# A change to a kernel

A Trainium2 kernel in raw Bass. Each change is traced through the code before it is run; then its result is given, and at the end why.

## The inputs

From the reference program:

~~~python
kernel_name = 'mk_decoder_preln_d1_seqx_r4_1d4873'
~~~

The reference program's inputs, by name, type and shape:

~~~text
x: float32 [8, 256, 256]
ctx_1024: float32 [8, 256, 256]
L0_attn_W_K: float32 [256, 256]
L0_attn_W_V: float32 [256, 256]
L0_attn_W1: float32 [64, 256]
L0_attn_W2: float32 [256, 64]
L0_attn_m1: float32 [64, 256]
L0_attn_m2: float32 [256, 64]
L0_xattn_Wq: float32 [256, 256]
L0_xattn_bq: float32 [256]
L0_xattn_Wk: float32 [256, 256]
L0_xattn_bk: float32 [256]
L0_xattn_Wv: float32 [256, 256]
L0_xattn_bv: float32 [256]
L0_ffn_Wqkv: float32 [6, 256, 3072]
L0_ffn_q_scale: float32 [6, 64]
L0_ffn_k_scale: float32 [6, 64]
L0_ffn_Wo: float32 [6, 1024, 256]
L0_ffn_ln_g: float32 [6, 256]
L0_ffn_ln_b: float32 [6, 256]
L0_ffn_W1: float32 [6, 256, 1364]
L0_ffn_b1: float32 [6, 1364]
L0_ffn_W2: float32 [6, 682, 256]
L0_ffn_b2: float32 [6, 256]
~~~

## The kernel

This version passes the check below. Parts that the changes do not touch are left out, as marked.

~~~python
import concourse.bass as bass
from concourse import mybir
from contextlib import ExitStack
FP32 = mybir.dt.float32
FP32R = mybir.dt.float32r
ALU = mybir.AluOpType
ACT = mybir.ActivationFunctionType
AXIS_X = mybir.AxisListType.X
P = 128
BATCH, TOKENS, DIM = 8, 256, 256
TILES = TOKENS // P
HALVES = DIM // P
MEMORY = 64
DEPTH, HEADS, HEAD_DIM, WINDOW = 6, 16, 64, 64
INNER = HEADS * HEAD_DIM
FFN = int(DIM * 4 * 2 / 3)
FFN_TILES = (FFN + P - 1) // P
FFN_REST = FFN - (FFN_TILES - 1) * P
# ... lines 19 to 23 left out
PAIRS = HEADS // 2
GROUPS = 2
GROUP_HEADS = HEADS // GROUPS
GROUP = GROUP_HEADS * HEAD_DIM
W1_COLS = 2 * FFN + FFN_TILES * P - FFN
BAND = TILES * P
# ... lines 30 to 32 left out
WIDE_FILLS = 7
WEIGHT_PIECES = (6, 6, 4, 3, 3, 3)
# ... lines 35 to 40 stand in the diff
    2: [("unit", 1, 3), ("rotate", 1, 2), ("turn", 1, 0)],
    3: [("rotate", 1, 3), ("project_out", 0), ("turn", 1, 1)],
# ... lines 43 to 49 left out
    11: [("value", 0), ("rotate", 0, 3), ("turn", 0, 1), ("unit", 0, 4), ("low", 0)],
    12: [("value", 1), ("down", 0), ("turn", 0, 2), ("low", 1)],
    13: [("value", 2), ("down", 1), ("turn", 0, 3), ("low", 2)],
# ... lines 53 to 64 stand in the diff
for _tick in range(HEADS):
    for _item in SCHEDULE[_tick]:
# ... lines 67 to 69 left out
def wait(eng, semaphore, value):
    if not isinstance(value, int) or value > 0:
        eng.wait_ge(semaphore, value)
def wait_apart(eng, semaphore, value, passed):
    eng.wait_ge(semaphore, value)
# ... lines 75 to 85 stand in the diff
        if isinstance(self.n, int) and HEADS * self.n + t - lag < 0:
            return None
        if not self.attend and t >= lag:
            return None
        return HEADS * self.n + t - lag
    def dense(self, t):
        for item in SCHEDULE[t]:
            kind = item[0]
            if kind in ("unit", "rotate", "turn"):
                if (self.late if item[1] else self.early):
                    yield item
            elif kind == "input":
                if self.early:
# ... lines 99 to 114 stand in the diff
                  switch="ffn", next_batch=1, ffn_batch=BATCH - 1))
    last = DEPTH - 1
    with eng.Fori(1, BATCH - 1) as b:
        slot(Slot(last * BATCH + b, last, next_batch=b + 1, ffn_batch=b - 1))
# ... lines 119 to 125 stand in the diff
        self.D = D
        self.qkv = two("w_qkv", [P, HALVES, 3, GROUPS, GROUP])
        self.out = two("w_out", [P, PAIRS, DIM])
        self.up = two("w_up", [P, HALVES, W1_COLS])
# ... lines 130 to 143 stand in the diff
        if blk < 2:
            return [[(s[:, k, c], self.qkv[0][:, k, c, blk, :], self.qkv[1][:, k, c, blk, :])] for k in range(HALVES) for c in range(3)]
        if blk == 2:
            return [[(s[:, k:k + 2], self.out[0][:, k:k + 2], self.out[1][:, k:k + 2])] for k in range(0, PAIRS, 2)]
        if blk < 5:
            pieces = []
            for a in range(0, FFN, 2 * P):
                b = min(a + 2 * P, FFN)
                at = FFN if blk == 3 else 0
                pieces.append([(s[:, :, a:b], self.up[0][:, :, at + a:at + b], self.up[1][:, :, at + a:at + b])])
            return pieces
# ... lines 155 to 188 stand in the diff
            return ctx.enter_context(nc.sbuf_tensor(name, shape, dt))
        def sem(name):
            return ctx.enter_context(nc.semaphore(name))
# ... lines 192 to 246 left out
        def _(sp):
            for k in range(QUAD):
                sp.dma_start(x[k][:], as_tiles(D["x"][k])).then_inc(x_in[0], 16)
            sp.dma_start(T["ident"][:], D["ident"]).then_inc(weights_in, 16)
            sp.dma_start(T["mask"][:], D["mask"]).then_inc(weights_in, 16)
            for dst, src in ((wk_mem, "mem_wk"), (w1t_mem, "mem_w1t"), (wq, "cross_wq"), (wk, "cross_wk"), (wv, "cross_wv")):
                sp.dma_start(dst[:], D[src].rearrange("(k p) n -> p k n", p=P)).then_inc(weights_in, 16)
            sp.dma_start(w2t_mem[:], D["mem_w2t"]).then_inc(weights_in, 16)
            sp.dma_start(bqk[:], D["cross_bqk"]).then_inc(weights_in, 16)
            sp.dma_start(bv[:], D["cross_bv"].broadcast_to([P, DIM])).then_inc(weights_in, 16)
            def load_context(k):
                sp.dma_start(ctxT[k % QUAD][:], D["ctxT"][k].rearrange("(k p) t -> p k t", p=P)).then_inc(ctx_in, 16)
            for k in range(QUAD):
                load_context(k)
# ... lines 261 to 273 stand in the diff
                    sp.dma_start(as_tiles(D["x2"][k]), x[k][:]).then_inc(x2_stored, 16)
                for j in range(QUAD):
                    k = i * QUAD + j
                    sp.wait_ge(normed, ln_index(i, 2, j) + 1)
                    sp.dma_start(as_tiles(D["y"][k]), y[j][:]).then_inc(y_stored, 16)
            sp.wait_ge(x2_stored, BATCH * 16)
            sp.wait_ge(y_stored, BATCH * 16)
# ... lines 281 to 355 left out
        def _(act):
            for i in range(QUADS):
                for j in range(QUAD):
# ... lines 359 to 365 stand in the diff
                for j in range(QUAD):
                    act.wait_ge(kv_ready, i * (2 * QUAD) + j + 1)
# ... lines 368 to 370 left out
                    last.then_inc(k_out, 1)
                for j in range(QUAD):
# ... lines 373 to 379 stand in the diff
                        act.wait_ge(y_stored, i * (16 * QUAD))
                    for m in range(HALVES):
                        last = act.activation(qT[j][:, m, :], bank[j][0][:, m, :], ACT.Identity, bias=bqk[:, m:m + 1])
                    last.then_inc(q_out, 1)
                for j in range(QUAD):
                    act.wait_ge(shift, i * QUAD + j + 1)
                    for t in range(TILES):
                        last = act.activation(pr[j][:, t, :], bank[j][1][:, t, :], ACT.Exp, bias=nb[j][:, t:t + 1],
# ... lines 388 to 394 stand in the diff
        @block.gpsimd
        def _(pool):
# ... lines 397 to 400 left out
            for i, s in LN_ORDER:
                for j in range(QUAD):
                    k = ln_index(i, s, j)
                    wait_apart(pool, moments, k + 1, passed)
                    pool.tensor_scalar(mv[j][:, :, 1], mv[j][:, :, 1], EPS, None, ALU.add).then_inc(pool_step, 1)
                    pool.wait_ge(pool_step, k + 2)
# ... lines 407 to 413 stand in the diff
            dve.tensor_copy(hidden_w[:], bank[0][1][:, :, 0:MEMORY]).then_inc(folded, 1)
# ... lines 415 to 434 left out
            for i in range(QUADS):
# ... lines 436 to 445 left out
                for j in range(QUAD):
# ... lines 447 to 450 left out
                    dve.tensor_scalar(nb[j][:], mx[j][:], -(DIM ** -0.5), None, ALU.mult).then_inc(shift, 1)
# ... lines 452 to 465 left out
def layers(nc, T, D, W):
    with ExitStack() as ctx:
        def sb(name, shape, dt=FP32):
            return ctx.enter_context(nc.sbuf_tensor(name, shape, dt))
        def sem(name):
            return ctx.enter_context(nc.semaphore(name))
        w_qkv, w_out, w_up, w_down = W.qkv, W.out, W.up, W.down
# ... lines 473 to 501 left out
        project = [ctx.enter_context(nc.psum_tensor(f"project{i}", [P, GROUP], FP32)) for i in range(2)]
        score = [ctx.enter_context(nc.psum_tensor(f"score{i}", [P, GROUP], FP32)) for i in range(2)]
        turned = ctx.enter_context(nc.psum_tensor("turned", [P, GROUP], FP32))
# ... lines 505 to 511 stand in the diff
        filled, act_read, dve_read = sem("filled"), sem("act_read"), sem("dve_read")
# ... lines 513 to 518 left out
        attn_projected, acc_read, shifted = sem("attn_projected"), sem("acc_read"), sem("shifted")
        ln_stated, ln_moments, ln_root, ln_done = sem("ln_stated"), sem("ln_moments"), sem("ln_root"), sem("ln_done")
        ln_floor = sem("ln_floor")
        wide_filled, wide_read = sem("wide_filled"), sem("wide_read")
        xn_high, xn_low = sem("xn_high"), sem("xn_low")
        h_high, h_low, h_used, res_ready = sem("h_high"), sem("h_low"), sem("h_used"), sem("res_ready")
# ... lines 525 to 532 left out
        def turn_fill(m, g, u):
# ... lines 534 to 544 stand in the diff
                wait(sp, parts_ready, layer * (BATCH * ROTATIONS))
                sp.dma_start(tables[:], D["rope"]).then_inc(tables_loaded, 16)
            def load_scales(layer):
                wait(sp, tables_built, layer)
                sp.dma_start(qk_scales[:], D["qk_scales"][layer].rearrange("(a b c) -> a b c", a=2, b=2).unsqueeze(0)
                             .broadcast_to([P, 2, 2, HEAD_DIM // 2])).then_inc(scales_loaded, 16)
            def load_mid(m, g):
                sp.wait_ge(act_read, unit_fill(m, g, 5))
                cols = slice(g * GROUP, (g + 1) * GROUP)
                sp.dma_start(v_mid[0:WINDOW, cols], v[WINDOW:P, 0, cols]).then_inc(mid_loaded, 16)
                sp.dma_start(v_mid[WINDOW:P, cols], v[0:WINDOW, 1, cols]).then_inc(mid_loaded, 16)
            def load_params(layer):
# ... lines 557 to 562 stand in the diff
                if s.early:
                    wait(sp, filled, n * FILLS + 2)
                    sp.dma_start(y_in[:], as_tiles(D["y"][s.next_batch])).then_inc(y_loaded, 16)
                if isinstance(n, int) and n == -1:
                    load_tables(0)
                    load_scales(0)
                    load_params(0)
# ... lines 570 to 575 stand in the diff
                    wait(sp, acc_read, f * 2 + 1 + 1)
                    if s.last:
                        sp.wait_ge(res_ready, f)
                    else:
                        wait(sp, xn_low, f + 1)
                    sp.dma_start(xn[1:SHIFT_WIDE + 1, :, P:DIM], res[0:SHIFT_WIDE, :, P:DIM]).then_inc(shifted, 16)
                    sp.dma_start(xn[SHIFT_WIDE + 1:P, :, P:DIM], res[SHIFT_WIDE:P - 1, :, P:DIM]).then_inc(shifted, 16)
                    sp.dma_start(xn[0:1, 1, P:DIM], res[P - 1:P, 0, P:DIM]).then_inc(shifted, 16)
# ... lines 584 to 610 stand in the diff
            PASSES = ((0, 0), (1, 0), (0, 1))
            def bank_free(x, m):
# ... lines 613 to 618 left out
                wait(pe, act_read, step * FILLS + y)
                if y <= DVE_READS:
                    wait(pe, dve_read, step * DVE_READS + y)
            def dense(s, item):
                n, kind = s.n, item[0]
# ... lines 624 to 632 left out
                elif kind == "unit":
                    g, u = item[1:]
# ... lines 635 to 641 stand in the diff
                    x = 2 + 10 * g + UNIT_AT[g][u]
# ... lines 643 to 648 left out
                elif kind == "turn":
# ... lines 650 to 655 left out
                    for p in range(4):
                        cols = slice(p * P, (p + 1) * P)
                        if u % 2:
                            last = pe.transpose(bank[:, cols], with_cos[:, u, cols], ident[:])
                        else:
                            pe.matmul(bank[:, cols], with_cos[:, u, cols], ident[:], start=True, stop=False, is_transpose=True)
                            last = pe.matmul(bank[:, cols], with_sin[:, u, cols], ident[:], start=False, stop=True, is_transpose=True)
                    last.then_inc(filled, 1)
# ... lines 664 to 670 stand in the diff
                        for a, w in PASSES:
                            last = pe.matmul(acc[:, t, :], oT[a][:, p, t * P:(t + 1) * P], w_out[w][:, p, :],
                                             start=(p == 0 and (a, w) == PASSES[0]), stop=(p == PAIRS - 1 and (a, w) == PASSES[-1]))
                    if t == TILES - 1:
                        last.then_inc(attn_projected, 1)
                elif kind == "norm_turn":
                    pe.wait_ge(ln_done, f + 1)
                    wait(pe, wide_read, f * WIDE_FILLS + 1)
# ... lines 679 to 681 left out
                    last.then_inc(wide_filled, 1)
                elif kind in ("gate", "value"):
# ... lines 684 to 691 stand in the diff
                        for h in range(HALVES):
                            for a, w in PASSES:
                                last = pe.matmul(wide[:, k, :], w_up[w][:, h, col:col + P], xnT[a][:, h, :],
                                                 start=(h == 0 and (a, w) == PASSES[0]), stop=(h == HALVES - 1 and (a, w) == PASSES[-1]))
                    last.then_inc(wide_filled, 1)
# ... lines 697 to 703 stand in the diff
                        j = 2 * i + k
                        rows = P if j < FFN_TILES - 1 else FFN_REST
# ... lines 706 to 710 left out
                    last.then_inc(h_used, 1)
            def pair_scores(s, t, H):
# ... lines 713 to 715 left out
                wait(pe, scores_masked, H)
                sides = [slice(HEAD_DIM * side, HEAD_DIM * side + HEAD_DIM) for side in range(2)]
                pe.sem_inc(passed, 1)
# ... lines 719 to 725 left out
            def turn_pair(t, H):
                pe.wait_ge(probs_scaled, H + 1)
                wait(pe, probsT_copied, H - 1)
# ... lines 729 to 733 left out
            def pair_mix(n, t, H, Q):
# ... lines 735 to 738 left out
                wait(pe, out_split, Q)
# ... lines 740 to 743 left out
                for o, cols, pT in sides:
                    pe.matmul(o[:, P:P + WINDOW], v_mid[:, cols], pT[:, P:P + WINDOW], start=True, stop=True)
                for o, cols, pT in sides:
# ... lines 747 to 752 stand in the diff
                        pair_scores(s, t, s.head(t, 0))
                    if t % 2 == 0 and s.head(t, 4) is not None:
                        pair_mix(s.n, (t - 4) % HEADS, s.head(t, 4), s.n * PAIRS + (t - 4) // 2)
                    if t % 2 == 1 and s.head(t, 2) is not None:
                        turn_pair((t - 2) % HEADS, s.head(t, 2))
                    for item in s.dense(t):
                        dense(s, item)
            pe.sem_inc(h_used, 1)
            run_slots(pe, slot)
        @block.scalar
        def _(act):
            def dense(s, item):
                n, kind = s.n, item[0]
                f = n - 1
                if kind == "input":
                    m = n + 1
                    for h in range(HALVES):
                        act.wait_ge(filled, m * FILLS + h + 1)
                        act.copy(xT[0][:, h, h:h + TOKENS], project[h][:, 0:TOKENS]).then_inc(act_read, 1)
                elif kind == "unit":
# ... lines 773 to 776 left out
                    if u < 4:
# ... lines 778 to 782 left out
                        act.copy(with_cos[:, u, :], bank[:]).then_inc(act_read, 1)
                    else:
                        wait(act, mixed, m * HEADS - HEADS + GROUP_HEADS * (g + 1) if not (isinstance(m, int) and m == 0) else 0)
                        act.copy(v[:, u - 4, g * GROUP:(g + 1) * GROUP], bank[:]).then_inc(act_read, 1)
                elif kind == "turn":
# ... lines 788 to 792 left out
                    dst = (kT if u % 2 else qT)[:, 4 * g:4 * g + 4, (u // 2) * P:(u // 2 + 1) * P]
                    act.copy(dst, bank[:].rearrange("p (a b) -> p a b", a=4)).then_inc(act_read, 1)
                elif kind == "norm_turn":
                    act.wait_ge(wide_filled, f * WIDE_FILLS + 1)
                    act.wait_ge(params_loaded, s.layer * 32 + 32)
                    at = 2 * FFN_TILES
# ... lines 799 to 804 left out
                elif kind == "gate":
                    i = item[1]
                    act.wait_ge(wide_filled, f * WIDE_FILLS + 2 + i)
                    if i == 0:
                        wait(act, h_low, f * 3 + 1)
# ... lines 810 to 814 left out
                elif kind == "value":
                    i = item[1]
                    act.wait_ge(wide_read, f * WIDE_FILLS + 5 + i + 1)
                    wait(act, h_used, f * 3 + i + 1)
                    if i < 2:
                        act.copy(hT[0][:], gates[:, 2 * i:2 * i + 2, :]).then_inc(h_high, 1)
                    else:
                        act.copy(hT[0][:, 0, :], gates[:, 4, :])
                        act.copy(hT[0][0:FFN_REST, 1, :], gates[0:FFN_REST, 5, :]).then_inc(h_high, 1)
            def slot(s):
                if isinstance(s.n, int) and s.n == -1:
                    act.wait_ge(cleared, 2)
                for t in range(HEADS):
                    H = s.head(t, 2)
                    if H is not None and t % 2 == 1:
                        act.wait_ge(probs_turned, H + 1)
                        wait(act, mixed, H - 1)
                        act.copy(probsT[:].rearrange("p a b -> p (a b)"), turned[:]).then_inc(probsT_copied, 2)
                    H = s.head(t, 4)
                    if H is not None and t % 2 == 0:
                        pair = ((t - 4) % HEADS) // 2
                        act.wait_ge(mixed, H + 2)
                        if pair == 0:
                            wait(act, attn_projected, s.n)
                        act.copy(oT[0][:, pair, :], mix[:, pair % 2, :]).then_inc(out_high, 1)
                    H = s.head(t, 0)
                    if H is not None:
                        act.wait_ge(scores_masked, H + 1)
                        for i in range(TILES):
                            cols = slice(i * P, (i + 1) * P)
                            last = act.activation(probs[:, t % 4, cols], probs[:, t % 4, cols], ACT.Exp,
                                                  bias=shift[:, t % 2, i:i + 1], scale=-1.0, accum_out=sums[:, t % 4, i:i + 1])
# ... lines 847 to 855 stand in the diff
            pool.memset(xn[0:1, 0, P:DIM], 0.0).then_inc(row_cleared, 1)
            for part in range(2):
                pool.memset(xT[part][:].bitcast(FP32), 0.0).then_inc(cleared, 1)
            def dense(s, item):
                n, kind = s.n, item[0]
                f = n - 1
                if kind == "rotate":
# ... lines 863 to 865 left out
                    if u % 2 == 0:
                        wait(pool, scores_masked, m * HEADS - HEADS + GROUP_HEADS * (g + 1) if not (isinstance(m, int) and m == 0) else 0)
# ... lines 868 to 884 left out
                elif kind == "norm_turn":
                    wait_apart(pool, xn_low, f + 1 + 1, passed)
                    if not s.last:
                        pool.memset(xn[0:1, 0, P:DIM], 0.0).then_inc(row_cleared, 1)
                    pool.wait_ge(params_loaded, s.layer * 32 + 32)
                    add = pool.tensor_tensor(res[:], res[:], b_down[:].unsqueeze(1).broadcast_to([P, TILES, DIM]), ALU.add)
                    if s.last:
                        add.then_inc(bias_added, 1)
                        pool.wait_ge(bias_added, s.ffn_batch + 1)
                        pool.wait_ge(x2_loaded, s.ffn_batch * 16 + 16)
                        add = pool.tensor_tensor(res[:], res[:], xn[:], ALU.add)
                        add.then_inc(x2_added, 1)
                        pool.wait_ge(x2_added, s.ffn_batch + 1)
                        pool.sem_inc(res_ready, 1)
                        pool.memset(xn[0:1, 0, P:DIM], 0.0).then_inc(row_cleared, 1)
                    else:
                        add.then_inc(res_ready, 1)
            def slot(s):
# ... lines 903 to 908 stand in the diff
            def build_tables(layer):
                dve.wait_ge(scales_loaded, layer * 16 + 16)
                dve.wait_ge(tables_loaded, layer * 16 + 16)
                for part in range(2):
                    scale = qk_scales[:, part].unsqueeze(1).broadcast_to([P, TILES, 2, HEAD_DIM // 2])
                    for k, sc in ((0, scale), (1, scale[:, :, ::-1, :])):
                        last = dve.tensor_tensor(tables[:, 2 * part + k].rearrange("p t (a b) -> p t a b", a=2),
                                                 tables[:, 2 * part + k].rearrange("p t (a b) -> p t a b", a=2), sc, ALU.mult)
                last.then_inc(tables_built, 1)
                dve.wait_ge(tables_built, layer + 1)
            def dense(s, item):
                n, kind = s.n, item[0]
                f = n - 1
                if kind == "input":
                    m = n + 1
                    for h in range(HALVES):
                        dve.wait_ge(act_read, m * FILLS + h + 1)
                        dve.tensor_tensor(xT[1][:, h, h:h + TOKENS], project[h][:, 0:TOKENS], xT[0][:, h, h:h + TOKENS].bitcast(FP32),
                                          ALU.subtract).then_inc(dve_read, 1)
                elif kind == "rotate":
# ... lines 929 to 935 left out
                    def table(k):
# ... lines 937 to 945 left out
                    dve.tensor_tensor(heads(with_cos[:, u, :]), heads(with_cos[:, u, :]), table(2 * c), ALU.mult).then_inc(parts_ready, 1)
# ... lines 947 to 984 left out
                elif kind == "low":
# ... lines 986 to 989 left out
                    else:
                        dve.tensor_tensor(hT[1][:, 0, :], gates[:, 4, :], hT[0][:, 0, :].bitcast(FP32), ALU.subtract)
                        dve.tensor_tensor(hT[1][0:FFN_REST, 1, :], gates[0:FFN_REST, 5, :], hT[0][0:FFN_REST, 1, :].bitcast(FP32),
                                          ALU.subtract).then_inc(h_low, 1)
                elif kind == "residual":
                    dve.wait_ge(h_used, f * 3 + 3 + 1)
                    dve.wait_ge(res_ready, f + 1)
                    dve.tensor_tensor(res[:], acc[:], res[:], ALU.add).then_inc(acc_read, 1)
            def slot(s):
                if isinstance(s.n, int) and s.n == -1:
                    build_tables(0)
                for t in range(HEADS):
                    h4 = (t - 1) % 4
                    before = s.head(t, 1)
                    if before is not None:
                        dve.wait_ge(exp_done, before + 1)
                        dve.reciprocal(inv_sums[:, h4, :], sums[:, h4, :]).then_inc(sums_inverted, 1)
                    H = s.head(t, 0)
                    if H is not None:
                        if t % GROUP_HEADS == 0:
                            dve.wait_ge(rotated, s.n * ROTATIONS + 4 * (t // GROUP_HEADS) + 4)
                        dve.wait_ge(scores_ready, H + 1)
                        wait(dve, probs_turned, H - 3)
                        dve.sem_inc(passed, 1)
                        for i, (a, b) in enumerate(((0, P), (P, BAND))):
                            last = dve.tensor_tensor_reduce(out=probs[:, t % 4, a:b], in0=score[t % 2][:, a:b], in1=mask[:, a:b],
                                                            scale=query_scale[:, i, t:t + 1], scalar=3e38, op0=ALU.add, op1=ALU.min,
                                                            accum_out=shift[:, t % 2, i:i + 1])
                        last.then_inc(scores_masked, 1)
                    if before is not None:
                        dve.wait_ge(sums_inverted, before + 1)
                        for i, (a, b) in enumerate(((0, P), (P, BAND))):
                            last = dve.tensor_scalar(probs[:, h4, a:b], probs[:, h4, a:b], inv_sums[:, h4, i:i + 1], None, ALU.mult)
                        last.then_inc(probs_scaled, 1)
                    if t % 2 == 0 and s.head(t, 4) is not None:
                        pair = ((t - 4) % HEADS) // 2
                        dve.wait_ge(out_high, s.n * PAIRS + (t - 4) // 2 + 1)
                        dve.tensor_tensor(oT[1][:, pair, :], mix[:, pair % 2, :], oT[0][:, pair, :].bitcast(FP32),
# ... lines 1028 to 1035 stand in the diff
                dve.sem_inc(semaphore, 1)
            run_slots(dve, slot)
def decoder_kernel(nc, D):
    with ExitStack() as ctx:
        T = {
            "ident": ctx.enter_context(nc.sbuf_tensor("ident", [P, P], FP32)),
            "mask": ctx.enter_context(nc.sbuf_tensor("mask", [P, BAND], FP32)),
            "half": ctx.enter_context(nc.sbuf_tensor("half", [P, GROUP_HEADS], FP32)),
        }
        W = Weights(nc, ctx, D)
# ... lines 1046 to 1068 left out
def kernel(**inputs):
# ... lines 1070 to 1072 left out
    a = {k: np.asarray(v) for k, v in inputs.items()}
    def columns(rows):
        tiles = (rows.shape[1] + P - 1) // P
# ... lines 1076 to 1081 stand in the diff
        "ctxT": a["ctx_1024"].transpose(0, 2, 1),
        "mem_wk": a["L0_attn_W_K"],
        "mem_w1t": a["L0_attn_W1"].T,
        "mem_w2t": a["L0_attn_W2"].T,
        "cross_wq": a["L0_xattn_Wq"],
        "cross_wk": a["L0_xattn_Wk"],
# ... lines 1088 to 1097 stand in the diff
        "qk_scales": np.concatenate([a["L0_ffn_q_scale"], a["L0_ffn_k_scale"]], axis=1),
    }
    arrays.update(shape_constants())
    arrays = {k: np.ascontiguousarray(v) for k, v in arrays.items()}
    nc = bacc.Bacc("TRN2", target_bir_lowering=False, num_devices=1)
# ... lines 1103 to 1108 stand in the diff
    r = run_bass_kernel_spmd(nc, [{f"in_{name}": v for name, v in arrays.items()}], core_ids=[0])
    return r.results[0]["out"]
~~~

## The check

Each version is built for the chip and then run in the instruction-level simulator with its race detector on. The run must end, and the outputs must be finite and agree with the reference within bounds. A version can fail by a data race, a semaphore race, a deadlock, NaN or inf, wrong values, a read of memory that it has not written, or a refusal by the build. The simulator fills memory that was never written with NaN and refuses most reads of bytes that still belong to an earlier tile. The race detector takes semaphore waits and drains, with what follows from them, as order. Queue order serves between TensorE's matmuls and transposes, except in the row-tile case below; on another engine it does not order a compute instruction's write after an earlier compute instruction's read, whatever the distance. It also counts as data races, when nothing orders them, two engines on one PSUM bank and 32-partition quadrant, reads included; two matmuls from different row tiles of one tiling mode into one bank and quadrant; and two Pool instructions in which different Q7 cores both read or both write the same 16 partitions, the cores being counted from each operand's start partition. A wait on an engine's compute instruction covers its earlier compute instructions. Most reads of SBUF or PSUM bytes last written under another tensor's name are refused, padding included.

## Change 1, to the kernel above

~~~diff
--- before.py
+++ after.py
@@ -35,6 +35,12 @@
 LAYER_PIECES = sum(WEIGHT_PIECES)
 PIECES_UPTO = [sum(WEIGHT_PIECES[:blk]) for blk in range(len(WEIGHT_PIECES) + 1)]
 WEIGHT_LOADS = (32, 64, 80, 112, 112, 144)
+LAYER_COLS = (HALVES * 3 * GROUP, HALVES * 3 * GROUP, PAIRS * DIM, HALVES * FFN, HALVES * FFN, FFN_TILES * DIM)
+COLS_UPTO = [sum(LAYER_COLS[:blk]) for blk in range(len(LAYER_COLS) + 1)]
+SLOT_CHUNKS, CHUNK_PIECES = 2, 2
+LAYER_CHUNKS = SLOT_CHUNKS * (BATCH - 2)
+CHUNK = COLS_UPTO[-1] // LAYER_CHUNKS
+PIECE = CHUNK // CHUNK_PIECES
 SCHEDULE = {
     0: [("unit", 1, 0)],
     1: [("rotate", 1, 0), ("unit", 1, 1), ("rotate", 1, 1), ("unit", 1, 2)],
@@ -53,12 +59,8 @@
     14: [("down", 2)],
     15: [("unit", 0, 5), ("residual",)],
 }
-SPLITS = {
-    "projections": {0: [(0, 0), (0, 1)], 3: [(0, 2), (0, 3)], 4: [(0, 4), (0, 5)],
-                    8: [(1, 0)], 9: [(1, 1)], 11: [(1, 2)], 12: [(1, 3)], 13: [(1, 4)], 14: [(1, 5)]},
-    "ffn": {7: [(2, 0), (2, 1)], 8: [(2, 2), (2, 3)], 11: [(3, 0), (3, 1)], 12: [(3, 2)], 13: [(4, 0), (4, 1)],
-            14: [(4, 2), (5, 0)], 15: [(5, 1), (5, 2)]},
-}
+SPLIT_HIGH = {3: [(0, 0), (0, 1)], 12: [(1, 0)], 13: [(1, 1)]}
+SPLIT_LOW = {4: [(0, 0), (0, 1)], 14: [(1, 0)], 15: [(1, 1)]}
 TABLES_TICK = 6
 SHIFT_WIDE = 112
 UNIT_AT, TRANSPOSE_AT = [{}, {}], [{}, {}]
@@ -75,11 +77,12 @@
     eng.sem_inc(passed, 1)
 class Slot:
     def __init__(self, n, layer=0, attend=True, ffn=True, late=True, early=True,
-                 late_layer=None, early_layer=None, switch=None, next_batch=None, ffn_batch=None):
+                 late_layer=None, early_layer=None, switch=None, next_batch=None, ffn_batch=None, chunk=None):
         self.n, self.layer, self.attend, self.ffn, self.late, self.early = n, layer, attend, ffn, late, early
         self.late_layer = layer if late_layer is None else late_layer
         self.early_layer = layer if early_layer is None else early_layer
         self.switch = switch
+        self.chunk = chunk
         self.last = isinstance(layer, int) and layer == DEPTH - 1
         self.next_batch, self.ffn_batch = next_batch, ffn_batch
     def head(self, t, lag):
@@ -99,16 +102,14 @@
                     yield item
             elif self.ffn:
                 yield item
-    def splits(self, t):
-        return SPLITS.get(self.switch, {}).get(t, [])
-def run_slots(eng, slot, before_layer=None):
+    def splits(self, table, t):
+        return table.get(t, []) if self.chunk is not None else []
+def run_slots(eng, slot):
     slot(Slot(-1, attend=False, ffn=False, late=False, next_batch=0))
     slot(Slot(0, ffn=False, next_batch=1))
     with eng.Fori(0, DEPTH - 1) as layer:
-        if before_layer:
-            before_layer(layer)
         with eng.Fori(1, BATCH - 1) as b:
-            slot(Slot(layer * BATCH + b, layer, next_batch=b + 1, ffn_batch=b - 1))
+            slot(Slot(layer * BATCH + b, layer, next_batch=b + 1, ffn_batch=b - 1, chunk=(b - 1) * SLOT_CHUNKS))
         slot(Slot(layer * BATCH + (BATCH - 1), layer, early_layer=layer + 1, switch="projections",
                   next_batch=0, ffn_batch=BATCH - 2))
         slot(Slot(layer * BATCH + BATCH, layer, late_layer=layer + 1, early_layer=layer + 1,
@@ -119,7 +120,7 @@
     slot(Slot(STEPS - 1, last, early=False, ffn_batch=BATCH - 2))
     slot(Slot(STEPS, last, attend=False, late=False, early=False, ffn_batch=BATCH - 1))
 class Weights:
-    STAGING = HALVES * 3 * GROUP
+    STAGING = (SLOT_CHUNKS + 1) * CHUNK
     def __init__(self, nc, ctx, D):
         def two(name, shape):
             return [ctx.enter_context(nc.sbuf_tensor(f"{name}{part}", shape, FP32R)) for part in range(2)]
@@ -130,14 +131,18 @@
         self.down = two("w_down", [P, FFN_TILES, DIM])
         self.staging = ctx.enter_context(nc.sbuf_tensor("staging", [P, self.STAGING], FP32))
         self.loaded, self.high, self.low = (ctx.enter_context(nc.semaphore(name)) for name in ("w_loaded", "w_high", "w_low"))
+        self.raw_loaded, self.chunk_high, self.chunk_low = (ctx.enter_context(nc.semaphore(name))
+                                                            for name in ("raw_loaded", "chunk_high", "chunk_low"))
+        self.chunk_stored = ctx.enter_context(nc.semaphore("chunk_stored"))
+        self.fetched = [ctx.enter_context(nc.semaphore(f"w_fetched{blk}")) for blk in range(len(LAYER_COLS))]
     def staged(self, blk):
         if blk < 2:
-            return self.staging[:].rearrange("p (k c n) -> p k c n", k=HALVES, c=3)
+            return self.staging[:, 0:HALVES * 3 * GROUP].rearrange("p (k c n) -> p k c n", k=HALVES, c=3)
         if blk == 2:
             return self.staging[:, 0:PAIRS * DIM].rearrange("p (k n) -> p k n", k=PAIRS)
         if blk == 5:
             return self.staging[:, 0:FFN_TILES * DIM].rearrange("p (k n) -> p k n", k=FFN_TILES)
-        at = 0 if blk == 3 else self.STAGING - HALVES * FFN
+        at = 0 if blk == 3 else HALVES * 3 * GROUP - HALVES * FFN
         return self.staging[:, at:at + HALVES * FFN].rearrange("p (k n) -> p k n", k=HALVES)
     def split_views(self, blk):
         s = self.staged(blk)
@@ -155,34 +160,73 @@
         pieces = [[(s[:, k:k + 2], self.down[0][:, k:k + 2], self.down[1][:, k:k + 2])] for k in (0, 2)]
         return pieces + [[(s[0:rows, k], self.down[0][0:rows, k], self.down[1][0:rows, k])
                           for k, rows in ((FFN_TILES - 2, P), (FFN_TILES - 1, FFN_REST))]]
-    def stage(self, sp, blk, layer):
+    def stage(self, sp, blk):
         if blk != 4:
-            wait(sp, self.low, layer * LAYER_PIECES + PIECES_UPTO[4 if blk == 5 else blk])
+            wait(sp, self.low, PIECES_UPTO[4 if blk == 5 else blk])
         dst = self.staged(blk)
         if blk < 2:
-            src = self.D["w_qkv"][layer].rearrange("(k p) (c g n) -> k p c g n", p=P, c=3, g=GROUPS)
+            src = self.D["w_qkv"].rearrange("(k p) (c g n) -> k p c g n", p=P, c=3, g=GROUPS)
             for k in range(HALVES):
                 sp.dma_start(dst[:, k], src[k, :, :, blk, :]).then_inc(self.loaded, 16)
         elif blk == 2:
-            sp.dma_start(dst, self.D["w_out"][layer].rearrange("(k p) n -> p k n", p=P)).then_inc(self.loaded, 16)
+            sp.dma_start(dst, self.D["w_out"].rearrange("(k p) n -> p k n", p=P)).then_inc(self.loaded, 16)
         elif blk < 5:
             cols = slice(FFN, 2 * FFN) if blk == 3 else slice(0, FFN)
-            sp.dma_start(dst, self.D["w_up"][layer][:, cols].rearrange("(k p) n -> p k n", p=P)).then_inc(self.loaded, 16)
+            sp.dma_start(dst, self.D["w_up"][:, cols].rearrange("(k p) n -> p k n", p=P)).then_inc(self.loaded, 16)
         else:
             full = (FFN_TILES - 1) * P
             sp.dma_start(dst[:, 0:FFN_TILES - 1],
-                         self.D["w_down"][layer][0:full, :].rearrange("(k p) n -> p k n", p=P)).then_inc(self.loaded, 16)
-            sp.dma_start(dst[0:FFN_REST, FFN_TILES - 1], self.D["w_down"][layer][full:FFN, :]).then_inc(self.loaded, 16)
-    def split_high(self, act, blk, piece, layer):
-        act.wait_ge(self.loaded, layer * WEIGHT_LOADS[-1] + WEIGHT_LOADS[blk])
+                         self.D["w_down"][0:full, :].rearrange("(k p) n -> p k n", p=P)).then_inc(self.loaded, 16)
+            sp.dma_start(dst[0:FFN_REST, FFN_TILES - 1], self.D["w_down"][full:FFN, :]).then_inc(self.loaded, 16)
+    def split_high(self, act, blk, piece):
+        act.wait_ge(self.loaded, WEIGHT_LOADS[blk])
         for raw, high, _ in self.split_views(blk)[piece]:
             last = act.copy(high, raw)
         last.then_inc(self.high, 1)
-    def split_low(self, dve, blk, piece, layer):
-        dve.wait_ge(self.high, layer * LAYER_PIECES + PIECES_UPTO[blk] + piece + 1)
+    def split_low(self, eng, blk, piece):
+        eng.wait_ge(self.high, PIECES_UPTO[blk] + piece + 1)
         for raw, high, low in self.split_views(blk)[piece]:
-            last = dve.tensor_tensor(low, raw, high.bitcast(FP32), ALU.subtract)
+            last = eng.tensor_tensor(low, raw, high.bitcast(FP32), ALU.subtract)
         last.then_inc(self.low, 1)
+    def chunk_views(self, h, piece=None):
+        a, b = (0, CHUNK) if piece is None else (piece * PIECE, (piece + 1) * PIECE)
+        return self.staging[:, h * CHUNK + a:h * CHUNK + b], self.staging[:, SLOT_CHUNKS * CHUNK + a:SLOT_CHUNKS * CHUNK + b]
+    def chunk_at(self, layer, chunk, h):
+        return layer * LAYER_CHUNKS + chunk + h
+    def load_chunk(self, sp, layer, chunk, h):
+        wait(sp, self.chunk_stored, self.chunk_at(layer, chunk, 0) * 32 + 1)
+        sp.dma_start(self.chunk_views(h)[0], self.D["w_next"][layer][:, chunk + h, :]).then_inc(self.raw_loaded, 16)
+    def chunk_split_high(self, act, layer, chunk, h, piece):
+        if piece == 0:
+            act.wait_ge(self.raw_loaded, self.chunk_at(layer, chunk, 0) * 16 + SLOT_CHUNKS * 16)
+            act.wait_ge(self.chunk_stored, self.chunk_at(layer, chunk, h) * 32 + 1)
+        raw, high = self.chunk_views(h, piece)
+        act.copy(high.bitcast(FP32R), raw).then_inc(self.chunk_high, 1)
+    def chunk_split_low(self, pool, layer, chunk, h, piece):
+        pool.wait_ge(self.chunk_high, self.chunk_at(layer, chunk, h) * CHUNK_PIECES + piece + 1)
+        raw, high = self.chunk_views(h, piece)
+        pool.tensor_tensor(raw.bitcast(FP32R), raw, high, ALU.subtract).then_inc(self.chunk_low, 1)
+    def store_chunk(self, sp, layer, chunk, h):
+        raw, high = self.chunk_views(h)
+        sp.wait_ge(self.chunk_high, self.chunk_at(layer, chunk, h) * CHUNK_PIECES + CHUNK_PIECES)
+        sp.dma_start(self.D["w_parts"][layer, 0][:, chunk + h, :], high).then_inc(self.chunk_stored, 16)
+        sp.wait_ge(self.chunk_low, self.chunk_at(layer, chunk, h) * CHUNK_PIECES + CHUNK_PIECES)
+        sp.dma_start(self.D["w_parts"][layer, 1][:, chunk + h, :], raw).then_inc(self.chunk_stored, 16)
+    def fetch(self, sp, blk, layer):
+        sp.wait_ge(self.chunk_stored, layer * (LAYER_CHUNKS * 32) + LAYER_CHUNKS * 32 + 1)
+        for part in range(2):
+            cols = self.D["w_parts"][layer, part].rearrange("p c n -> p (c n)")[:, COLS_UPTO[blk]:COLS_UPTO[blk + 1]]
+            if blk < 2:
+                dst = self.qkv[part][:, :, :, blk, :]
+                cols = cols.rearrange("p (k c n) -> p k c n", k=HALVES, c=3)
+            elif blk == 2:
+                dst, cols = self.out[part][:], cols.rearrange("p (k n) -> p k n", k=PAIRS)
+            elif blk < 5:
+                dst = self.up[part][:, :, FFN:2 * FFN] if blk == 3 else self.up[part][:, :, 0:FFN]
+                cols = cols.rearrange("p (k n) -> p k n", k=HALVES)
+            else:
+                dst, cols = self.down[part][:], cols.rearrange("p (k n) -> p k n", k=FFN_TILES)
+            sp.dma_start(dst.bitcast(FP32), cols).then_inc(self.fetched[blk], 16)
 def front(nc, T, D, W):
     with ExitStack() as ctx:
         def sb(name, shape, dt=FP32):
@@ -261,13 +305,13 @@
             for k in range(QUAD, BATCH):
                 sp.dma_start(x[k][:], as_tiles(D["x"][k])).then_inc(x_in[1], 16)
             for blk in range(len(WEIGHT_PIECES) - 1):
-                W.stage(sp, blk, 0)
+                W.stage(sp, blk)
             for i in range(QUADS):
                 if i > 0:
                     sp.wait_ge(kv_ready, i * (2 * QUAD))
                     for j in range(QUAD):
                         load_context(i * QUAD + j)
-                    W.stage(sp, len(WEIGHT_PIECES) - 1, 0)
+                    W.stage(sp, len(WEIGHT_PIECES) - 1)
                 for j in range(QUAD):
                     k = i * QUAD + j
                     sp.wait_ge(cross_added, k + 1)
@@ -359,7 +403,7 @@
                     act.wait_ge(turned, (i * 2 + 0) * QUAD + j + 1)
                     act.copy(xnT[j][:], bank[j][0][:]).then_inc(turned_out, 1)
                 for piece in range(WEIGHT_PIECES[3 * i]):
-                    W.split_high(act, 3 * i, piece, 0)
+                    W.split_high(act, 3 * i, piece)
                 for j in range(QUAD):
                     act.wait_ge(hid_ready, i * QUAD + j + 1)
                     act.activation(hidT[j][:], bank[j][1][0:MEMORY, 0, :], ACT.Gelu).then_inc(hid_act, 1)
@@ -373,7 +417,7 @@
                     act.wait_ge(turned, (i * 2 + 1) * QUAD + j + 1)
                     act.copy(xnT[j][:], bank[j][0][:]).then_inc(turned_out, 1)
                 for piece in range(WEIGHT_PIECES[1 + 3 * i]):
-                    W.split_high(act, 1 + 3 * i, piece, 0)
+                    W.split_high(act, 1 + 3 * i, piece)
                 for j in range(QUAD):
                     act.wait_ge(q_ready, i * QUAD + j + 1)
                     if i > 0:
@@ -388,7 +432,7 @@
                                               scale=DIM ** -0.5, accum_out=sm[j][:, t:t + 1])
                     last.then_inc(probs, 1)
                 for piece in range(WEIGHT_PIECES[2 + 3 * i]):
-                    W.split_high(act, 2 + 3 * i, piece, 0)
+                    W.split_high(act, 2 + 3 * i, piece)
                 for j in range(QUAD):
                     act.wait_ge(probs_turned, i * QUAD + j + 1)
                     act.copy(prT[j][:], bank[j][0][:]).then_inc(probs_out, 1)
@@ -407,7 +451,7 @@
                     pool.tensor_tensor(rstd[j][:], mv[j][:, :, 1], T["half"][:, 0:TILES], ALU.pow).then_inc(root, 1)
                 for blk in {(0, 0): (0,), (0, 1): (1, 2), (0, 2): (3,), (1, 1): (4, 5)}.get((i, s), ()):
                     for piece in range(WEIGHT_PIECES[blk]):
-                        W.split_low(pool, blk, piece, 0)
+                        W.split_low(pool, blk, piece)
         @block.vector
         def _(dve):
             dve.wait_ge(folded_ready, 1)
@@ -505,7 +549,7 @@
         mix = ctx.enter_context(nc.psum_tensor("mix", [P, 2, TOKENS], FP32))
         wide = ctx.enter_context(nc.psum_tensor("wide", [P, 2, TOKENS], FP32))
         acc = ctx.enter_context(nc.psum_tensor("acc", [P, TILES, DIM], FP32))
-        w_low = W.low
+        w_fetched = W.fetched
         params_loaded, scales_loaded, tables_built = sem("params_loaded"), sem("scales_loaded"), sem("tables_built")
         cleared, mid_loaded = sem("cleared"), sem("mid_loaded")
         y_loaded, res_loaded, y_stored = sem("y_loaded"), sem("res_loaded"), sem("y_stored")
@@ -534,11 +578,10 @@
             return m * FILLS + (2 + 10 * g + TRANSPOSE_AT[g][u])
         def rotation(m, g, u):
             return m * ROTATIONS + (4 * g + u + 1)
-        def last_use(blk, piece, layer):
+        def last_use(blk, layer):
             m = layer * BATCH
             return [(filled, m * FILLS - FILLS + (2 + UNIT_AT[0][5])), (filled, m * FILLS - FILLS + (12 + UNIT_AT[1][5])),
-                    (attn_projected, m), (wide_filled, m * WIDE_FILLS - WIDE_FILLS + 2 + piece),
-                    (wide_filled, m * WIDE_FILLS - WIDE_FILLS + 5 + piece), (h_used, m * 3 - 3 + piece + 1 + 1)][blk]
+                    (attn_projected, m), (wide_filled, m * WIDE_FILLS), (wide_filled, m * WIDE_FILLS), (h_used, m * 3 + 1)][blk]
         @block.sync
         def _(sp):
             def load_tables(layer):
@@ -557,6 +600,9 @@
                 wait(sp, acc_read, layer * (2 * BATCH) + 1)
                 sp.dma_start(params[:], D["params"][layer]).then_inc(params_loaded, 16)
                 sp.dma_start(b_down[:], D["b_down"][layer].unsqueeze(0).broadcast_to([P, DIM])).then_inc(params_loaded, 16)
+            def fetch(blk, layer):
+                sp.wait_ge(*last_use(blk, layer + 1))
+                W.fetch(sp, blk, layer)
             def slot(s):
                 n = s.n
                 f = n - 1
@@ -570,6 +616,12 @@
                 if s.ffn:
                     wait(sp, y_stored, f * 16 + 1)
                     sp.dma_start(res[:], as_tiles(D["y"][s.ffn_batch])).then_inc(res_loaded, 16)
+                if s.chunk is not None:
+                    for h in range(SLOT_CHUNKS):
+                        W.load_chunk(sp, s.layer, s.chunk, h)
+                if s.switch == "projections":
+                    fetch(0, s.layer)
+                    load_scales(s.layer + 1)
                 if s.switch == "projections":
                     load_tables(s.layer + 1)
                 if s.ffn:
@@ -584,27 +636,32 @@
                 if s.late:
                     load_mid(n, 1)
                 if s.switch == "projections":
-                    W.stage(sp, 1, s.layer + 1)
-                    W.stage(sp, 2, s.layer + 1)
+                    fetch(1, s.layer)
                 if s.switch == "ffn":
-                    W.stage(sp, 3, s.layer + 1)
-                    W.stage(sp, 4, s.layer + 1)
-                    W.stage(sp, 5, s.layer + 1)
+                    fetch(2, s.layer)
+                if s.chunk is not None:
+                    W.store_chunk(sp, s.layer, s.chunk, 0)
+                if s.switch == "ffn":
+                    fetch(3, s.layer)
+                    fetch(4, s.layer)
                 if s.ffn and s.last:
                     sp.wait_ge(xn_low, f + 1 + 1)
                     sp.dma_start(xn[:], as_tiles(D["x2"][s.ffn_batch])).then_inc(x2_loaded, 16)
                 if s.early:
                     load_mid(n + 1, 0)
+                if s.chunk is not None:
+                    W.store_chunk(sp, s.layer, s.chunk, 1)
                 if s.ffn:
                     wait(sp, acc_read, f * 2 + 2 + 1)
                     sp.dma_start(as_tiles(D["out" if s.last else "y"][s.ffn_batch]), res[:]).then_inc(y_stored, 16)
                 if s.switch == "ffn":
+                    fetch(5, s.layer)
                     load_params(s.layer + 1)
-            def before_layer(layer):
-                W.stage(sp, 0, layer + 1)
-                load_scales(layer + 1)
             sp.sem_inc(y_stored, 1)
-            run_slots(sp, slot, before_layer)
+            sp.sem_inc(W.chunk_stored, 1)
+            for blk in range(len(LAYER_COLS)):
+                sp.sem_inc(W.fetched[blk], 1)
+            run_slots(sp, slot)
             sp.wait_ge(y_stored, STEPS * 16 + 1)
         @block.tensor
         def _(pe):
@@ -635,7 +692,7 @@
                     m = n if g else n + 1
                     c, t = (u % 2, u // 2) if u < 4 else (2, u - 4)
                     if u == 0:
-                        pe.wait_ge(w_low, (s.late_layer if g else s.early_layer) * LAYER_PIECES + PIECES_UPTO[g + 1])
+                        pe.wait_ge(w_fetched[g], (s.late_layer if g else s.early_layer) * 32 + 1)
                         if g == 0:
                             pe.wait_ge(act_read, m * FILLS + 2)
                             pe.wait_ge(dve_read, m * DVE_READS + 2)
@@ -664,7 +721,7 @@
                 elif kind == "project_out":
                     t = item[1]
                     if t == 0:
-                        pe.wait_ge(w_low, s.layer * LAYER_PIECES + PIECES_UPTO[3])
+                        pe.wait_ge(w_fetched[2], s.layer * 32 + 1)
                         pe.wait_ge(out_split, f * PAIRS + PAIRS)
                         wait(pe, acc_read, f * 2 + 1)
                     for p in range(PAIRS):
@@ -684,8 +741,10 @@
                     i = item[1]
                     x = 2 + i if kind == "gate" else 5 + i
                     if x == 2:
-                        pe.wait_ge(w_low, s.layer * LAYER_PIECES + PIECES_UPTO[5])
+                        pe.wait_ge(w_fetched[3], s.layer * 32 + 1)
                         pe.wait_ge(xn_low, f + 1 + 1)
+                    elif x == 5:
+                        pe.wait_ge(w_fetched[4], s.layer * 32 + 1)
                     pe.wait_ge(wide_read, f * WIDE_FILLS + x - 1 + 1)
                     for k in range(2):
                         col = (2 * i + k) * P + (FFN if kind == "gate" else 0)
@@ -697,7 +756,7 @@
                 elif kind == "down":
                     i = item[1]
                     if i == 0:
-                        pe.wait_ge(w_low, s.layer * LAYER_PIECES + PIECES_UPTO[6])
+                        pe.wait_ge(w_fetched[5], s.layer * 32 + 1)
                         pe.wait_ge(acc_read, f * 2 + 1 + 1)
                     pe.wait_ge(h_low, f * 3 + i + 1 + 1)
                     for k in range(2):
@@ -747,6 +806,7 @@
                     pe.matmul(o[:, P + WINDOW:TOKENS], v[:, 1, cols], pT[:, P + WINDOW:TOKENS], start=True, stop=True).then_inc(mixed, 1)
             def slot(s):
                 if isinstance(s.n, int) and s.n == -1:
+                    pe.wait_ge(W.low, LAYER_PIECES)
                     pe.wait_ge(cleared, 2)
                 for t in range(HEADS):
                     if t % 2 == 0 and s.head(t, 0) is not None:
@@ -847,9 +907,8 @@
                         last.then_inc(exp_done, 1)
                     for item in s.dense(t):
                         dense(s, item)
-                    for blk, piece in s.splits(t):
-                        act.wait_ge(*last_use(blk, piece, s.layer + 1))
-                        W.split_high(act, blk, piece, s.layer + 1)
+                    for h, piece in s.splits(SPLIT_HIGH, t):
+                        W.chunk_split_high(act, s.layer, s.chunk, h, piece)
             run_slots(act, slot)
         @block.gpsimd
         def _(pool):
@@ -903,6 +962,8 @@
                 for t in range(HEADS):
                     for item in s.dense(t):
                         dense(s, item)
+                    for h, piece in s.splits(SPLIT_LOW, t):
+                        W.chunk_split_low(pool, s.layer, s.chunk, h, piece)
             run_slots(pool, slot)
         @block.vector
         def _(dve):
@@ -1028,8 +1089,6 @@
                                           ALU.subtract).then_inc(out_split, 1)
                     for item in s.dense(t):
                         dense(s, item)
-                    for blk, piece in s.splits(t):
-                        W.split_low(dve, blk, piece, s.layer + 1)
                     if s.switch == "projections" and t == TABLES_TICK:
                         build_tables(s.layer + 1)
             for semaphore in (acc_read, xn_low, wide_read, h_low):
@@ -1076,6 +1135,15 @@
         padded = np.zeros((rows.shape[0], tiles * P), rows.dtype)
         padded[:, :rows.shape[1]] = rows
         return padded.reshape(rows.shape[0], tiles, P).transpose(0, 2, 1)
+    def next_weights(qkv, out, up, down):
+        layers = len(qkv)
+        qkv = qkv.reshape(layers, HALVES, P, 3, GROUPS, GROUP).transpose(0, 2, 4, 1, 3, 5).reshape(layers, P, COLS_UPTO[2])
+        out = out.reshape(layers, PAIRS, P, DIM).transpose(0, 2, 1, 3).reshape(layers, P, LAYER_COLS[2])
+        up = up.reshape(layers, HALVES, P, 2, FFN).transpose(0, 2, 3, 1, 4)[:, :, ::-1].reshape(layers, P, 2 * HALVES * FFN)
+        padded = np.zeros((layers, FFN_TILES * P, DIM), down.dtype)
+        padded[:, :FFN] = down
+        down = padded.reshape(layers, FFN_TILES, P, DIM).transpose(0, 2, 1, 3).reshape(layers, P, LAYER_COLS[5])
+        return np.concatenate([qkv, out, up, down], axis=2).reshape(layers, P, LAYER_CHUNKS, CHUNK)
     b1 = a["L0_ffn_b1"]
     arrays = {
         "x": a["x"],
@@ -1088,10 +1156,11 @@
         "cross_wv": a["L0_xattn_Wv"],
         "cross_bqk": np.concatenate([columns(a["L0_xattn_bq"][None])[0], columns(a["L0_xattn_bk"][None])[0]], axis=1),
         "cross_bv": a["L0_xattn_bv"][None],
-        "w_qkv": a["L0_ffn_Wqkv"],
-        "w_out": a["L0_ffn_Wo"],
-        "w_up": a["L0_ffn_W1"],
-        "w_down": a["L0_ffn_W2"],
+        "w_qkv": a["L0_ffn_Wqkv"][0],
+        "w_out": a["L0_ffn_Wo"][0],
+        "w_up": a["L0_ffn_W1"][0],
+        "w_down": a["L0_ffn_W2"][0],
+        "w_next": next_weights(a["L0_ffn_Wqkv"][1:], a["L0_ffn_Wo"][1:], a["L0_ffn_W1"][1:], a["L0_ffn_W2"][1:]),
         "b_down": a["L0_ffn_b2"],
         "params": np.concatenate([columns(b1[:, :FFN]), columns(b1[:, FFN:]), columns(a["L0_ffn_ln_g"]),
                                   columns(a["L0_ffn_ln_b"])], axis=2),
@@ -1103,6 +1172,7 @@
     D = {name: nc.dram_tensor(f"in_{name}", v.shape, mybir.dt.from_np(v.dtype), kind="ExternalInput").ap()
          for name, v in arrays.items()}
     D["out"] = nc.dram_tensor("out", (BATCH, TOKENS, DIM), FP32, kind="ExternalOutput").ap()
+    D["w_parts"] = nc.dram_tensor("w_parts_scratch", (DEPTH - 1, 2, P, LAYER_CHUNKS, CHUNK), FP32, kind="Internal").ap()
     for name in ("x2", "y"):
         D[name] = nc.dram_tensor(f"{name}_scratch", (BATCH, TOKENS, DIM), FP32, kind="Internal").ap()
     decoder_kernel(nc, D)
~~~

### Trace

1. Hunks in order.
- Constants: `LAYER_COLS`, `CHUNK`, `PIECE`.
- `SPLIT_HIGH`/`SPLIT_LOW` replace `SPLITS`.
- `Slot` gains `chunk`; `before_layer` goes.
- `STAGING` becomes `(SLOT_CHUNKS + 1) * CHUNK`; semaphores `raw_loaded`, `chunk_high`, `chunk_low`, `chunk_stored` and six `fetched` are new.
- `stage`, `split_high` and `split_low` lose the layer; chunk methods and `fetch` are new.
- Front: calls without the layer.
- `last_use` is per block; SP gets load, store and fetch calls; `load_scales` moves.
- PE waits on `w_fetched` in place of `w_low`, plus one wait on `W.low`.
- ACT and Pool get chunk splits; DVE loses its splits.
- Host: `next_weights`, `w_next`, DRAM scratch `w_parts`.

2. Sizes. FFN = int(2048/3) = 682, FFN_TILES = 6, FFN_REST = 42. `LAYER_COLS` = 3072, 3072, 2048, 1364, 1364, 1536; the sums are 0, 3072, 6144, 8192, 9556, 10920, 12456. `LAYER_CHUNKS` = 2*6 = 12, `CHUNK` = 1038 exactly, `PIECE` = 519 exactly. `STAGING` = 3114 against 3072, growth 168 bytes per partition. `staged(4)` keeps its place, 1708 to 3072, because its base is now written as `HALVES * 3 * GROUP - HALVES * FFN`. The front's layout is unchanged.

3. Host layout against `fetch`. QKV becomes (layer, p, g, k, c, n), so block 0 or 1 is "(k c n)" per partition, as `fetch` unpacks it. Up is transposed to (layer, p, half, k, n) and reversed on the half, so gate columns FFN:2*FFN come first; block 3 writes `FFN:2 * FFN`. Down is padded to 768 rows, so all 128 partitions of the sixth tile have zeros or data. `w_next[0]` is layer 1; loop layers 0..4 use indices 0..4. The values match.

4. Loop trips. `Fori(1, 7)` gives b = 1..6, chunk = 0, 2, ..., 10; `chunk + h` is 0..11. With layer 4 the last `chunk_at` is 59. No index leaves `w_next` or `w_parts`.

5. Does the first `load_chunk` overwrite staging while the front still splits? Its wait is only `chunk_stored >= 1`, met by `sp.sem_inc(W.chunk_stored, 1)`; the removed staging waited on `low`. SP in slot 0, however, passes `wait(sp, filled, n * FILLS + 2)` with n = 0, and PE fills only after `pe.wait_ge(W.low, LAYER_PIECES)`. Pool's last `low` follows ACT's `high`. So all front reads of staging precede slot 1's load. The same PE wait covers PE's first reads of the layer-0 weights.

6. Raw buffers in slot b = 1, layer 0. Both loads wait for 1 and add 16 each. ACT at tick 3 waits `raw_loaded >= 32`, the full sum, so no partial count of two transfers in flight passes. Middle, b = 4: chunk = 6, loads wait 193 = 6*32+1, which is six chunks with both stores. ACT waits 6*16+32 = 128 = eight loads. Last, layer 4, b = 6: chunk_at 58, loads wait 1857, ACT waits 960. A later load needs all stores complete, so it cannot fill an earlier wait.

7. One high buffer serves both h. Can ACT at tick 12 overwrite what Pool or the store of h = 0 still reads? For h = 1 ACT waits `chunk_stored >= 1*32+1 = 33`: high and low stores both done. The low store was issued after `chunk_low >= 2`, so Pool's reads of both high pieces are done too. Increments of h = 1's stores need ACT's own later pieces. The next slot's h = 0 waits 65. The overwrite is ordered by the `chunk_stored` line.

8. Pool's in-place subtract writes raw after ACT read that piece: `chunk_high >= at*2 + piece + 1`. All operands are SBUF, start at partition 0, and lie in one tensor named `staging`; GpSimd is legal there, and the front already ran `split_low` on Pool with an FP32R output. The low store waits for two pieces. DMA views are FP32 on both sides (`dst.bitcast(FP32)`), so no cast arises; the Trainium skill ties casting DMAs, float32r destinations included, to the GpSimd queue. The bits in `w_parts` are those that ACT and Pool rounded.

9. Shape of the `fetch` DMA. The QKV destination is [128, 2, 3, 512], k step 3072, c step 1024, so k and c merge into one step; the source row is contiguous. The up destination is rows of 682 with step 1450. Each stays within a partition and steps partitions only in dim 0.

10. Are the stores visible to `fetch`? It waits `layer*384 + 384 + 1`, which is 385 for layer 0: 12 chunks of 32 plus the start 1. Full counts mean landed data, so reading `w_parts` in DRAM is ordered.

11. WAR of the resident weights, layer 0, `last_use(blk, 1)`, m = 8. Blocks 0 and 1 keep their formulas: units of step 7, run in slots 6 and 7. `fetch(0)` and `fetch(1)` sit in slot 7, `fetch(1)` after `load_mid(n, 1)`. Block 2 waits `attn_projected >= 8`, reached in slot 8. Blocks 3 and 4 wait `wide_filled >= 56` = 8*7. Suspicion: the last value tile reads columns 640..767, into gate columns from 682. The wait for 56 includes the value fills, so fetching the gate half is safe. Block 5 waits `h_used >= 25` = 24 plus the initial 1.

12. Readers. Layer 1 waits 33 = two DMAs of 16 plus 1, on a semaphore per block. Gate takes `w_fetched[3]` at x = 2, value `w_fetched[4]` at x = 5, on PE after gate; value's spill into gate columns is therefore loaded as well. The last layer waits 161 = 5*32+1. Layer 2's fetch is issued only after PE's later use, so it cannot satisfy layer 1's wait. The padding 1364..1450 is untouched by the fetches.

13. Deadlock? SP before the loads waits on the previous slot's fills and y store, so ACT's tick 3 gets its data. Store 0 follows the shift block and `load_mid(n, 1)`, whose waits concern the early ticks, and needs Pool tick 4; ACT's tick 12 then proceeds. `load_mid(n + 1, 0)` needs ACT tick 15, which follows ACT's tick 13. Store 1 needs Pool tick 15, fed by ACT ticks 12 and 13. In slot 8, fetches 3 and 4 hold SP until tick 13, before `load_mid(n + 1, 0)` at tick 15. Exact ticks of the middle schedule are left out; the printed order shows no cycle.

14. Moved `load_scales(layer + 1)` still waits `tables_built >= layer + 1`, and `build_tables` still waits `scales_loaded`. It comes after `fetch(0)`, whose waits concern earlier slots, and before tick 6 needs it. The removed DVE splits leave no wait for their counts, since PE now uses `w_fetched` and waits on `W.low` only for the front's `LAYER_PIECES`.

15. Forecast. No fault was found. The riskiest new access is ACT's rewrite of the shared high buffer, closed by `act.wait_ge(self.chunk_stored, self.chunk_at(layer, chunk, h) * 32 + 1)`. Residual risk lies in the builder's view of register-indexed DRAM views and FP32-written FP32R weights, and in the unseen ticks. A pass is expected.

Verdict before the run: it passes the check (chance of passing: 80 in 100).

### Result

The version passed the check. It also gave the right result on a Trainium2 chip.

## Why change 1 passed

A near version failed with a data race:

~~~text
RaceCondition: Single-core race (core 0)
READ(w_up0) without proper synchronization with prior op WRITE(w_up0) that updates w_fetched3 to 17, but this READ only waited on w_fetched3 >= 1. The prior op is SDMA packets on HWDGE queue of SP (qSPDynamicHW) engines 0,1,2,3,4,5,6,7,8,9,10,11,12,13,14,15 (#184 on engine 0).
[cut]
~~~

From that version to this one:

~~~diff
--- before.py
+++ after.py
@@ -582,6 +582,5 @@
             m = layer * BATCH
             return [(filled, m * FILLS - FILLS + (2 + UNIT_AT[0][5])), (filled, m * FILLS - FILLS + (12 + UNIT_AT[1][5])),
-                    (attn_projected, m), (wide_filled, m * WIDE_FILLS - WIDE_FILLS + 4),
-                    (wide_filled, m * WIDE_FILLS), (h_used, m * 3 + 1)][blk]
+                    (attn_projected, m), (wide_filled, m * WIDE_FILLS), (wide_filled, m * WIDE_FILLS), (h_used, m * 3 + 1)][blk]
         @block.sync
         def _(sp):
@@ -1091,4 +1090,6 @@
                     for item in s.dense(t):
                         dense(s, item)
+                    if s.switch == "projections" and t == TABLES_TICK:
+                        build_tables(s.layer + 1)
             for semaphore in (acc_read, xn_low, wide_read, h_low):
                 dve.sem_inc(semaphore, 1)
~~~

The break seen in the near run is overwriting the gate half of `w_up` while layer 0 still uses it. FFN is 682 and the gate columns start there. The last value tile (`i` = 2, `k` = 1) has `col` 640 and reads `w_up[w][:, h, col:col + P]`, columns 640 to 767, so it crosses into gate columns 682 to 767. The gate half is therefore last read by a value fill.

A step has seven wide fills: one turn, three gate, three value. For layer 0 the switch waits with `m` = 8. The passing `(wide_filled, m * WIDE_FILLS)` gives 56, every fill of the last step. The near version's `m * WIDE_FILLS - WIDE_FILLS + 4` gives 53, which of the last step covers only the turn and gate fills. The diff also restores the `build_tables(s.layer + 1)` call on DVE; that call works on `tables` and `qk_scales`, not on `w_up`, so it is not what this message reports, and what its absence alone would do was not run.

Its message fits: a READ of `w_up0` that had waited `w_fetched3 >= 1` (layer 0's `s.layer * 32 + 1`) races with the SP-queue write that brings `w_fetched3` to 17, the first of block 3's two DMAs. The printed part of the message names no reading instruction, but the columns leave one: the gate fills are covered by the wait for 53, the other value tiles end at column 639, and block 3's DMA writes from 682, so the reader is the third value fill's matmul. The rule comes from the code: a buffer may be refilled only after its last reader, here one that reaches past its own half.

The trace in hindsight. The forecast was right. Step 11 decided it: it asks about columns 640 to 767 entering the gate half from 682 and closes the doubt with the wait for 56, which includes the value fills. The near run confirms that exact hazard. Recounted: 12456 / 12 = 1038, 6*32+1 = 193, 58*32+1 = 1857, 385 and 161 all hold. Step 15 names the shared high buffer as riskiest; no run shows what dropping that wait would do (not run). The pass settles the doubts about register-indexed DRAM views and FP32-written FP32R weights, and the chip run gave the right result. Step 13 rested partly on schedule ticks that were left out.

To carry over. When resident weights are refilled in separate column ranges, find the last reader of each range by its actual columns, padded or rounded-up tiles included, and make the refill wait on that reader's count.
